# A change to a kernel

A Trainium2 kernel in raw Bass. Each change is traced through the code before it is run; then its result is given, and at the end why.

## The inputs

From the reference program:

~~~python
kernel_name = 'mk_dlrm_tower_d1_rec_r8_10e807'
~~~

The reference program's inputs, by name, type and shape:

~~~text
r_dense_features: float32 [2048, 128]
ids: int32 [2048, 26]
tbl_0: float32 [1000, 128]
tbl_1: float32 [1250, 128]
tbl_2: float32 [1250, 128]
tbl_3: float32 [125000, 128]
tbl_4: float32 [12500, 128]
tbl_5: float32 [12500, 128]
tbl_6: float32 [1250, 128]
tbl_7: float32 [1000, 128]
tbl_8: float32 [12500, 128]
tbl_9: float32 [1250, 128]
tbl_10: float32 [1250, 128]
tbl_11: float32 [1250, 128]
tbl_12: float32 [1250, 128]
tbl_13: float32 [1250, 128]
tbl_14: float32 [12500, 128]
tbl_15: float32 [1000, 128]
tbl_16: float32 [1000, 128]
tbl_17: float32 [1250, 128]
tbl_18: float32 [1250, 128]
tbl_19: float32 [1250, 128]
tbl_20: float32 [12500, 128]
tbl_21: float32 [1000, 128]
tbl_22: float32 [1250, 128]
tbl_23: float32 [1250, 128]
tbl_24: float32 [12500, 128]
tbl_25: float32 [1000, 128]
W_top1: float32 [607, 512]
b_top1: float32 [512]
W_top2: float32 [512, 256]
b_top2: float32 [256]
W_top3: float32 [256, 1]
~~~

## The kernel

This version passes the check below.

~~~python
import concourse.bass as bass
from concourse import mybir
from contextlib import ExitStack
F32 = mybir.dt.float32
BF16 = mybir.dt.bfloat16
F16 = mybir.dt.float16
I32 = mybir.dt.int32
ACT = mybir.ActivationFunctionType
ALU = mybir.AluOpType
P = 128
TABLES = 26
VECS = TABLES + 1
SLOTS = 32
SHIFTS = (VECS - 1) // 2
PAIRS = VECS * SHIFTS
VECS_PER_CHUNK = 9
CHUNKS = VECS // VECS_PER_CHUNK
CHUNK = VECS_PER_CHUNK * SHIFTS
QUADS = P // 4
STATIONARY = 3 * SLOTS + VECS
PER_FILL = 4
FILLS = QUADS // PER_FILL
PICKED = [0, 7, 15, 16, 21]
ROWS = 1000
PARTS = 8
ROWS_PER_PART = ROWS // PARTS
SPLIT = 3
GATHERED = [f for f in range(TABLES) if f not in PICKED]
DENSE = len(GATHERED)
ORDER = [*GATHERED, TABLES, *PICKED]
GROUP = 4
GROUPS = [list(range(g, min(g + GROUP, DENSE + 1))) for g in range(0, DENSE + 1, GROUP)]
NG = len(GROUPS)
NP = len(PICKED)
PICK_USES = [(NP + 1) // 2, NP // 2]
EARLY = 2
SPLIT_ORDER = [*range(EARLY, NP), *range(EARLY)]
FOLD_GROUPS, L1_GROUPS, L2_GROUPS, REST_GROUPS = (0, 1), (2,), (3,), range(4, NG)
L1_GAP, TURN_GAP, PLACE_GAP, GRAM_GAP = range(4)
GAPS = 4
TURN_GAP_AFTER = 1
L2_AFTER = 3
PICKS = NP * PARTS * SPLIT
PICK_SHARES = [10, 10, 16]
PICK_SHARES.append(PICKS // 2 - sum(PICK_SHARES))
PICK_AT = [sum((PICK_SHARES * 2)[:k]) for k in range(2 * GAPS + 1)]
PICK_AT_FIRST = [0, 0, PARTS * SPLIT, PARTS * SPLIT, 2 * PARTS * SPLIT, *PICK_AT[GAPS + 1:]]
def pick_range(i, s, gap):
    at = PICK_AT_FIRST if isinstance(i, int) and i == 0 else PICK_AT
    return at[s * GAPS + gap], at[s * GAPS + gap + 1]
def picks_complete(i, s, *gaps):
    per_table = PARTS * SPLIT
    return [k for gap in gaps for k in range(NP)
            if pick_range(i, s, gap)[0] < (k + 1) * per_table <= pick_range(i, s, gap)[1]]
def onehots_built(k, n):
    return n if k < EARLY else n + 1
def picks_done(k, n):
    return n * PICK_USES[k % 2] + k // 2
def groups_of(i):
    if isinstance(i, int) and i == 0:
        return [*GROUPS[:-1], [*GROUPS[-1], *range(DENSE + 1, DENSE + 1 + EARLY)]]
    return GROUPS
def pair_rows():
    rows = []
    for v in range(VECS):
        for k in range(1, SHIFTS + 1):
            a, b = sorted((ORDER[v], ORDER[(v + k) % VECS]))
            if b == TABLES:
                rows.append(P + a)
            else:
                rows.append(P + TABLES + a * TABLES - a * (a + 1) // 2 + b - a - 1)
    return rows
def dlrm_tower(nc, dense, ids, picked_ids, tables, w1_pairs, w1_dense, b1, w2, b2, w3, eye, row_of, out):
    B = dense.shape[0]
    TILES = B // P
    ROUNDS = TILES // 2
    WIDE = 2 * P
    H1, H2 = w2.shape
    M1 = H1 // P
    dense_v = dense.rearrange("(p t) d -> p t d", t=TILES)
    ids_v = ids.rearrange("(p t) f -> p t f", t=TILES)
    out_v = out.rearrange("(p t) o -> p (t o)", t=TILES)
    ctx = ExitStack()
    with ctx:
        def sb(name, shape, dt=F32):
            return ctx.enter_context(nc.sbuf_tensor(name, shape, dt))
        def pb(name, shape):
            return ctx.enter_context(nc.psum_tensor(name, shape, F32))
        def sem(name):
            return ctx.enter_context(nc.semaphore(name))
        ident = sb("ident", [P, P])
        rowid = sb("rowid", [ROWS_PER_PART, PARTS])
        w1p = sb("w1p", [CHUNK, CHUNKS, H1])
        w1d2 = sb("w1d2", [P, 2, H1])
        w1d = sb("w1d", [P, H1])
        w2s = sb("w2s", [P, M1, H2])
        b1s = sb("b1s", [P, M1])
        b2s = sb("b2s", [P, H2])
        w3s = sb("w3s", [P, H2])
        idx = [sb(f"idx{s}", [P, TABLES], I32) for s in range(2)]
        rows = [sb(f"rows{s}", [P, DENSE + 1 + EARLY, P]) for s in range(2)]
        vecs = [sb(f"vecs{s}", [P, P, SLOTS]) for s in range(2)]
        blocks = sb("blocks", [P, QUADS, VECS])
        dots = sb("dots", [P, VECS + SHIFTS, SLOTS])
        packed = sb("packed", [P, PAIRS])
        pairs = sb("pairs", [CHUNK, CHUNKS, P])
        h1 = sb("h1", [P, M1, P])
        z2 = sb("z2", [P, H2])
        weighted = sb("weighted", [P, H2])
        y = sb("y", [P, TILES])
        idb = sb("idb", [ROWS_PER_PART, NP, WIDE], I32)
        idh = sb("idh", [ROWS_PER_PART, NP, WIDE], F16)
        onehot = [sb(f"onehot{k}", [ROWS_PER_PART, PARTS, WIDE], BF16) for k in range(NP)]
        parts = [sb(f"parts{k}", [ROWS_PER_PART, PARTS, SPLIT, P], BF16) for k in range(NP)]
        picks = sb("picks", [P, NP, WIDE])
        table = [sb(f"table{k}", [ROWS_PER_PART, PARTS, P]) for k in range(NP)]
        rest = [sb(f"rest{k}", [ROWS_PER_PART, PARTS, P]) for k in range(2)]
        def shifted_of(first, last):
            flat = dots[:, :, :].rearrange("p a b -> p (a b)")
            return bass.AP(tensor=flat.tensor, offset=flat.offset + SLOTS + first * (SLOTS + 1),
                           ap=[list(flat.ap[0]), [SLOTS + 1, last - first], [SLOTS, SHIFTS]])
        turned = [pb(f"turned{b}", [P, GROUP, P]) for b in range(2)]
        gram = [pb(f"gram{b}", [P, 512]) for b in range(2)]
        picked = [pb(f"picked{b}", [P, 512]) for b in range(2)]
        small = pb("small", [P, 512])
        pre1 = pb("pre1", [P, M1, P])
        pairs_ps = small[0:CHUNK, 0:CHUNKS * P].rearrange("p (c s) -> p c s", c=CHUNKS)
        pre2 = small[:, 0:H2]
        final_pairs0 = gram[1][0:CHUNK, 0:P]
        final_pre1 = [pre1[:, 0, :], picked[0][:, 0:P], picked[1][:, 0:P], turned[1][:, 0, :]]
        eye_landed = sem("eye_landed")
        rowid_landed = sem("rowid_landed")
        weights_landed = sem("weights_landed")
        table_landed = [sem(f"table_landed{k}") for k in range(NP)]
        first_kept = sem("first_kept")
        second_kept = sem("second_kept")
        rest_left = sem("rest_left")
        last_kept = sem("last_kept")
        early_ids_landed = sem("early_ids_landed")
        late_ids_landed = sem("late_ids_landed")
        ids_cast = sem("ids_cast")
        onehot_ready = [sem(f"onehot_ready{k}") for k in range(NP)]
        picked_full = [sem(f"picked_full{b}") for b in range(2)]
        picked_kept = [sem(f"picked_kept{b}") for b in range(2)]
        placed = sem("placed")
        idx_landed = [sem(f"idx_landed{s}") for s in range(2)]
        dense_landed = [sem(f"dense_landed{s}") for s in range(2)]
        rows_landed = [[sem(f"rows_landed{s}_{g}") for g in range(NG)] for s in range(2)]
        extra_landed = [sem(f"extra_landed{s}") for s in range(2)]
        rows_used = [sem(f"rows_used{s}") for s in range(2)]
        gathers_begun = sem("gathers_begun")
        w1d_summed = sem("w1d_summed")
        pads_zeroed = sem("pads_zeroed")
        blocks_zeroed = sem("blocks_zeroed")
        turned_full = [sem(f"turned_full{b}") for b in range(2)]
        turned_kept = [sem(f"turned_kept{b}") for b in range(2)]
        gram_full = [sem(f"gram_full{b}") for b in range(2)]
        gram_kept = [sem(f"gram_kept{b}") for b in range(2)]
        dots_ready = sem("dots_ready")
        packed_ready = sem("packed_ready")
        pairs_full = sem("pairs_full")
        pairs_kept = sem("pairs_kept")
        pre1_full = sem("pre1_full")
        h1_ready = sem("h1_ready")
        pre2_full = sem("pre2_full")
        z2_ready = sem("z2_ready")
        y_ready = sem("y_ready")
        stored = sem("stored")
        WEIGHT_DMAS = 6
        LATE = NP - EARLY
        def upper_half(t):
            return t[:, :, :].bitcast(BF16).rearrange("p c (d h) -> p c d h", h=2)[:, :, :, 1]
        def load_picked_ids(eng, first, last, r, landed):
            src = picked_ids[first:last, r, :]
            src = bass.AP(tensor=src.tensor, offset=src.offset, ap=[[0, ROWS_PER_PART]] + [list(a) for a in src.ap])
            eng.dma_start(idb[:, first:last, :], src).then_inc(landed, 16)
        def on_all(v):
            return bass.AP(tensor=v.tensor, offset=v.offset, ap=[[0, P], list(v.ap[0])])
        block = ctx.enter_context(nc.Block())
        @block.sync
        def _(sp):
            def load_tile(i, s):
                sp.wait_ge(rows_used[s], i + 1)
                sp.dma_start(idx[s][:, :], ids_v[:, i * 2 + s, :]).then_inc(idx_landed[s], 16)
                sp.dma_start(rows[s][:, DENSE, :], dense_v[:, i * 2 + s, :]).then_inc(dense_landed[s], 16)
            def load_table(k):
                src = tables[PICKED[k]].rearrange("(p c) d -> p c d", c=PARTS)
                sp.dma_start(table[k][:, :, :], src).then_inc(table_landed[k], 16)
            def round_(i, builds_early):
                sp.wait_ge(onehot_ready[NP - 1], onehots_built(NP - 1, i))
                load_picked_ids(sp, EARLY, NP, i + 1, late_ids_landed)
                if builds_early:
                    sp.wait_ge(onehot_ready[EARLY - 1], onehots_built(EARLY - 1, i + 1))
                    load_picked_ids(sp, 0, EARLY, i + 2, early_ids_landed)
                load_tile(i + 1, 0)
                load_tile(i + 1, 1)
            load_tile(0, 0)
            load_table(SPLIT_ORDER[0])
            sp.dma_start(rowid[:, :], row_of).then_inc(rowid_landed, 16)
            load_picked_ids(sp, EARLY, NP, 0, late_ids_landed)
            for k in SPLIT_ORDER[1:]:
                load_table(k)
            load_picked_ids(sp, 0, EARLY, 1, early_ids_landed)
            sp.dma_start(ident[:, :], eye).then_inc(eye_landed, 16)
            load_tile(0, 1)
            sp.dma_start(w1d2[:, :, :], w1_dense.rearrange("(a p) n -> p a n", a=2)).then_inc(weights_landed, 16)
            sp.dma_start(w1p[:, :, :], w1_pairs.rearrange("(c p) n -> p c n", c=CHUNKS)).then_inc(weights_landed, 16)
            sp.dma_start(w2s[:, :, :], w2.rearrange("(c p) n -> p c n", p=P)).then_inc(weights_landed, 16)
            with nc.allow_non_contiguous_dma(reason="a few hundred words, once"):
                sp.dma_start(b1s[:, :], b1.rearrange("(c p) -> p c", p=P)).then_inc(weights_landed, 16)
            sp.dma_start(b2s[:, :], on_all(b2)).then_inc(weights_landed, 16)
            sp.dma_start(w3s[:, :], on_all(w3.rearrange("n o -> (n o)"))).then_inc(weights_landed, 16)
            with sp.Fori(0, ROUNDS - 2) as i:
                round_(i, True)
            round_(ROUNDS - 2, False)
            sp.wait_ge(y_ready, TILES)
            sp.dma_start(out_v, y[:, :]).then_inc(stored, 16)
            sp.wait_ge(stored, 16)
        @block.gpsimd
        def _(pool):
            for free in (*rows_used, *turned_kept, *gram_kept, *picked_kept, dots_ready):
                pool.sem_inc(free, 1)
            def round_(i):
                for s in range(2):
                    pool.wait_ge(idx_landed[s], (i + 1) * 16)
                    pool.sem_inc(gathers_begun, 1)
                    for g, group in enumerate(GROUPS):
                        for v in group:
                            if v != DENSE:
                                f = ORDER[v]
                                pool.indirect_dma_start(
                                    rows[s][:, v, :], None, tables[f],
                                    bass.IndirectOffsetOnAxis(ap=idx[s][:, f:f + 1], axis=0),
                                ).then_inc(rows_landed[s][g], 16)
                    for v in groups_of(i)[-1][len(GROUPS[-1]):]:
                        f = ORDER[v]
                        pool.indirect_dma_start(
                            rows[s][:, v, :], None, tables[f],
                            bass.IndirectOffsetOnAxis(ap=idx[s][:, f:f + 1], axis=0),
                        ).then_inc(extra_landed[s], 16)
            round_(0)
            with pool.Fori(1, ROUNDS) as i:
                round_(i)
        def keep_turned(eng, copy, i, s, bank, groups=range(NG)):
            for g, group in enumerate(groups_of(i)):
                r = s * NG + g
                if r % 2 == bank and g in groups:
                    eng.wait_ge(turned_full[bank], i * NG + (r // 2 + 1))
                    dst = vecs[s][:, :, group[0]:group[-1] + 1].rearrange("p (q j) v -> p v j q", j=4)
                    src = turned[bank][:, 0:len(group), :].rearrange("p v (j q) -> p v j q", j=4)
                    copy(dst, src).then_inc(turned_kept[bank], 1)
        def keep_gram(eng, copy, i, s, quadrants):
            for n in range(FILLS):
                eng.wait_ge(gram_full[n % 2], i * FILLS + (s * FILLS // 2 + n // 2 + 1))
                if n == 0:
                    eng.wait_ge(dots_ready, i * 2 + (1 + s))
                for j in quadrants:
                    src = gram[n % 2][32 * j:32 * j + VECS, 0:PER_FILL * 4 * VECS]
                    src = src.rearrange("p (q j v) -> p q j v", j=4, v=VECS)[:, :, j, :]
                    last = copy(blocks[32 * j:32 * j + VECS, n * PER_FILL:(n + 1) * PER_FILL, :], src)
                last.then_inc(gram_kept[n % 2], 1)
        @block.scalar
        def _(act):
            def split_first(at):
                k = SPLIT_ORDER[at]
                act.wait_ge(table_landed[k], 16)
                nc.scalar.copy(parts[k][:, :, 0, :], upper_half(table[k])).then_inc(first_kept, 1)
            def split_second(at):
                k = SPLIT_ORDER[at]
                act.wait_ge(rest_left, at + 1)
                nc.scalar.copy(parts[k][:, :, 1, :], upper_half(rest[at % 2])).then_inc(second_kept, 1)
            def keep_picked(k, n):
                b = k % 2
                act.wait_ge(picked_full[b], picks_done(k, n))
                if not (isinstance(n, int) and n == 0):
                    act.wait_ge(placed, n * 2)
                nc.scalar.copy(picks[:, k, :], picked[b][:, 0:WIDE]).then_inc(picked_kept[b], 1)
            def place(i, s):
                first = len(groups_of(i)[-1]) - len(GROUPS[-1])
                dst = vecs[s][:, :, DENSE + 1 + first:VECS].rearrange("p (q j) v -> p v j q", j=4)
                src = picks[:, first:NP, s * P:(s + 1) * P].rearrange("p v (j q) -> p v j q", j=4)
                nc.scalar.copy(dst, src).then_inc(placed, 1)
            def relu_h1(tiles):
                act.wait_ge(pre1_full, tiles + 1)
                for m in range(M1):
                    nc.scalar.activation(h1[:, m, :], pre1[:, m, :], ACT.Relu,
                                         bias=b1s[:, m:m + 1]).then_inc(h1_ready, 1)
            def place_both(i, s, picks_next):
                if s == 0:
                    for b in range(2):
                        act.wait_ge(picked_kept[b], i * PICK_USES[b] + PICK_USES[b])
                    place(i, 0)
                elif picks_next:
                    keep_complete(i, s, L1_GAP, TURN_GAP)
                keep_gram(act, nc.scalar.copy, i, s, (0, 1))
                if s == 0:
                    place(i, 1)
            def keep_complete(i, s, *gaps):
                for k in picks_complete(i, s, *gaps):
                    keep_picked(k, i + 1)
            def pack(i, s):
                act.wait_ge(dots_ready, i * 2 + (1 + s + 1))
                nc.scalar.copy(packed[:, :].rearrange("p (v k) -> p v k", k=SHIFTS),
                               shifted_of(0, VECS)).then_inc(packed_ready, 1)
            def keep_pairs(i, s):
                act.wait_ge(pairs_full, i * 2 + (s + 1))
                nc.scalar.copy(pairs[:, :, :], pairs_ps).then_inc(pairs_kept, 1)
            def slot(i, s, picks_next):
                relu_h1(i * 2 + (s - 1))
                keep_turned(act, nc.scalar.copy, i, s, 1)
                place_both(i, s, picks_next)
                if picks_next:
                    keep_complete(i, s, *((L1_GAP, TURN_GAP) if s == 0 else ()), PLACE_GAP)
                pack(i, s)
                if picks_next:
                    keep_complete(i, s, GRAM_GAP)
                keep_pairs(i, s)
            def first_slot():
                for at in range(LATE):
                    split_first(at)
                    split_second(at)
                    if 1 <= at:
                        keep_picked(SPLIT_ORDER[at - 1], 0)
                keep_turned(act, nc.scalar.copy, 0, 0, 1, (1,))
                split_first(LATE)
                keep_picked(SPLIT_ORDER[LATE - 1], 0)
                split_first(LATE + 1)
                split_second(LATE)
                keep_turned(act, nc.scalar.copy, 0, 0, 1, range(2, NG))
                for b in range(2):
                    act.wait_ge(picked_kept[b], PICK_USES[b])
                place(0, 0)
                act.wait_ge(blocks_zeroed, 1)
                split_second(LATE + 1)
                keep_gram(act, nc.scalar.copy, 0, 0, (0, 1))
                place(0, 1)
                keep_complete(0, 0, TURN_GAP)
                pack(0, 0)
                keep_complete(0, 0, GRAM_GAP)
                keep_pairs(0, 0)
                act.wait_ge(weights_landed, 16 * WEIGHT_DMAS)
            def last_slot(i):
                keep_turned(act, nc.scalar.copy, i, 1, 1, FOLD_GROUPS)
                keep_turned(act, nc.scalar.copy, i, 1, 1, L1_GROUPS)
                relu_h1(TILES - 2)
                keep_turned(act, nc.scalar.copy, i, 1, 1, L2_GROUPS)
                keep_turned(act, nc.scalar.copy, i, 1, 1, REST_GROUPS)
                keep_gram(act, nc.scalar.copy, i, 1, (0, 1))
                act.wait_ge(dots_ready, TILES + 1)
                by_vec = packed[:, :].rearrange("p (v k) -> p v k", k=SHIFTS)
                nc.scalar.copy(by_vec[:, 0:VECS_PER_CHUNK, :], shifted_of(0, VECS_PER_CHUNK)).then_inc(packed_ready, 1)
                act.wait_ge(dots_ready, TILES + 2)
                nc.scalar.copy(by_vec[:, VECS_PER_CHUNK:VECS, :],
                               shifted_of(VECS_PER_CHUNK, VECS)).then_inc(packed_ready, 1)
                act.wait_ge(pairs_full, TILES)
                nc.scalar.copy(pairs[:, 0, :], final_pairs0).then_inc(pairs_kept, 1)
                act.wait_ge(pairs_full, TILES + 1)
                nc.scalar.copy(pairs[:, 1:CHUNKS, :], pairs_ps[:, 1:CHUNKS, :]).then_inc(pairs_kept, 1)
                for m in range(M1):
                    act.wait_ge(pre1_full, TILES - 1 + (m + 1))
                    nc.scalar.activation(h1[:, m, :], final_pre1[m], ACT.Relu,
                                         bias=b1s[:, m:m + 1]).then_inc(h1_ready, 1)
            first_slot()
            slot(0, 1, True)
            with act.Fori(1, ROUNDS - 1) as i:
                for s in range(2):
                    slot(i, s, True)
            slot(ROUNDS - 1, 0, False)
            last_slot(ROUNDS - 1)
        @block.vector
        def _(dve):
            for s in range(2):
                nc.vector.memset(vecs[s][:, :, VECS:SLOTS], 0.0).then_inc(pads_zeroed, 1)
            nc.vector.memset(blocks[:, :, :], 0.0).then_inc(blocks_zeroed, 1)
            def split(at):
                k = SPLIT_ORDER[at]
                dve.wait_ge(table_landed[k], 16)
                if at >= 2:
                    dve.wait_ge(second_kept, at - 1)
                    dve.wait_ge(last_kept, at - 1)
                nc.vector.tensor_tensor(rest[at % 2][:, :, :], table[k][:, :, :], upper_half(table[k]),
                                        ALU.subtract).then_inc(rest_left, 1)
                dve.wait_ge(rest_left, at + 1)
                nc.vector.tensor_tensor(parts[k][:, :, 2, :], rest[at % 2][:, :, :], upper_half(rest[at % 2]),
                                        ALU.subtract).then_inc(last_kept, 1)
            def build(k, n, landed, casts):
                dve.wait_ge(landed, onehots_built(k, n) * 16)
                if not (isinstance(n, int) and n == (1 if k < EARLY else 0)):
                    dve.wait_ge(picked_full[k % 2], picks_done(k, n - 1))
                nc.vector.tensor_copy(idh[:, k, :], idb[:, k, :]).then_inc(ids_cast, 1)
                dve.wait_ge(ids_cast, casts + 1)
                for c in range(PARTS):
                    last = nc.vector.tensor_scalar(onehot[k][:, c, :], idh[:, k, :], rowid[:, c:c + 1], None,
                                                   ALU.is_equal)
                last.then_inc(onehot_ready[k], 1)
            def builds(i, s, first, last, picks_next, builds_early):
                if s == 0 and picks_next:
                    for k in range(EARLY + first, EARLY + last):
                        build(k, i + 1, late_ids_landed, i * NP + (NP + k - EARLY))
                if s == 1 and builds_early:
                    for k in range(first, last):
                        build(k, i + 2, early_ids_landed, i * NP + (NP + LATE + k))
            by_vec = blocks[:, :, :].rearrange("p q v -> p v q")
            def keep_blocks(i, s):
                keep_gram(dve, nc.vector.tensor_copy, i, s, (2, 3))
                for b in range(2):
                    dve.wait_ge(gram_kept[b], i * (2 * FILLS) + (1 + (s + 1) * FILLS))
            def fold():
                nc.vector.transpose(dots[:, 0:VECS, :], by_vec)
                nc.vector.transpose(dots[:, VECS:VECS + SHIFTS, :], by_vec[:, 0:SHIFTS, :]).then_inc(dots_ready, 1)
            def layer3(tiles):
                dve.wait_ge(pre2_full, tiles + 1)
                if not (isinstance(tiles, int) and tiles == 0):
                    dve.wait_ge(y_ready, tiles)
                nc.vector.tensor_tensor(z2[:, :], pre2, b2s[:, :], ALU.add).then_inc(z2_ready, 1)
                dve.wait_ge(z2_ready, tiles + 1)
                nc.vector.scalar_tensor_tensor(weighted[:, :], z2[:, :], 0.0, w3s[:, :], ALU.max, ALU.mult,
                                               accum_out=y[:, bass.ds(tiles, 1)]).then_inc(y_ready, 1)
            def slot(i, s, picks_next, builds_early):
                keep_turned(dve, nc.vector.tensor_copy, i, s, 0, (0,))
                builds(i, s, 0, 1, picks_next, builds_early)
                keep_turned(dve, nc.vector.tensor_copy, i, s, 0, range(1, NG))
                layer3(i * 2 + (s - 1))
                keep_blocks(i, s)
                fold()
                builds(i, s, 1, LATE if s == 0 else EARLY, picks_next, builds_early)
            def first_slot():
                for at, k in enumerate(SPLIT_ORDER[:LATE]):
                    build(k, 0, late_ids_landed, at)
                    split(at)
                keep_turned(dve, nc.vector.tensor_copy, 0, 0, 0, (0,))
                build(0, 1, early_ids_landed, LATE)
                keep_turned(dve, nc.vector.tensor_copy, 0, 0, 0, (2,))
                split(LATE)
                build(1, 1, early_ids_landed, LATE + 1)
                dve.wait_ge(weights_landed, 16 * WEIGHT_DMAS)
                nc.vector.tensor_tensor(w1d[:, :], w1d2[:, 0, :], w1d2[:, 1, :], ALU.add).then_inc(w1d_summed, 1)
                keep_turned(dve, nc.vector.tensor_copy, 0, 0, 0, range(4, NG))
                split(LATE + 1)
                dve.wait_ge(blocks_zeroed, 1)
                keep_blocks(0, 0)
                fold()
                builds(0, 0, 0, LATE, True, True)
            def last_slot(i):
                for groups in (FOLD_GROUPS, L1_GROUPS, L2_GROUPS):
                    keep_turned(dve, nc.vector.tensor_copy, i, 1, 0, groups)
                layer3(TILES - 2)
                keep_turned(dve, nc.vector.tensor_copy, i, 1, 0, REST_GROUPS)
                keep_blocks(i, 1)
                first = VECS_PER_CHUNK + SHIFTS
                nc.vector.transpose(dots[:, 0:first, :], by_vec[:, 0:first, :]).then_inc(dots_ready, 1)
                nc.vector.transpose(dots[:, first:VECS, :], by_vec[:, first:VECS, :])
                nc.vector.transpose(dots[:, VECS:VECS + SHIFTS, :], by_vec[:, 0:SHIFTS, :]).then_inc(dots_ready, 1)
                layer3(TILES - 1)
            dve.wait_ge(rowid_landed, 16)
            first_slot()
            slot(0, 1, True, True)
            with dve.Fori(1, ROUNDS - 2) as i:
                for s in range(2):
                    slot(i, s, True, True)
            for s in range(2):
                slot(ROUNDS - 2, s, True, False)
            slot(ROUNDS - 1, 0, False, False)
            last_slot(ROUNDS - 1)
        @block.tensor
        def _(pe):
            def pick(n, first, last):
                for at in range(first, last):
                    k, (a, c) = at // (PARTS * SPLIT), divmod(at % (PARTS * SPLIT), PARTS)
                    b = k % 2
                    begins, ends = at % (PARTS * SPLIT) == 0, (at + 1) % (PARTS * SPLIT) == 0
                    if begins:
                        pe.wait_ge(onehot_ready[k], onehots_built(k, n))
                        pe.wait_ge(picked_kept[b], picks_done(k, n))
                    if c == 0 and isinstance(n, int) and n == (1 if k < EARLY else 0):
                        pe.wait_ge((first_kept, second_kept, last_kept)[a], SPLIT_ORDER.index(k) + 1)
                    product = nc.tensor.matmul(picked[b][:, 0:WIDE], parts[k][:, c, a, :], onehot[k][:, c, :],
                                               start=begins, stop=ends)
                    if ends:
                        product.then_inc(picked_full[b], 1)
            def layer1(tiles, s):
                pe.wait_ge(pairs_kept, tiles + 1)
                dense_t = vecs[s][:, :, DENSE].rearrange("p (q j) -> p j q", j=4)
                for m in range(M1):
                    nc.tensor.matmul(pre1[:, m, :], w1d[:, m * P:(m + 1) * P], dense_t,
                                     start=True, stop=False)
                    for c in range(CHUNKS):
                        last = nc.tensor.matmul(pre1[:, m, :], w1p[:, c, m * P:(m + 1) * P], pairs[:, c, :],
                                                start=False, stop=(c == CHUNKS - 1))
                last.then_inc(pre1_full, 1)
            def layer2(tiles):
                for c in range(M1):
                    pe.wait_ge(h1_ready, tiles * M1 + (c + 1))
                    last = nc.tensor.matmul(pre2, h1[:, c, :], w2s[:, c, :], start=(c == 0), stop=(c == M1 - 1))
                last.then_inc(pre2_full, 1)
            def turn(i, s, groups=range(NG)):
                for g in groups:
                    group = groups_of(i)[g]
                    r = s * NG + g
                    n = sum(v != DENSE for v in GROUPS[g])
                    if n:
                        pe.wait_ge(rows_landed[s][g], i * (16 * n) + 16 * n)
                    if len(group) > len(GROUPS[g]):
                        pe.wait_ge(extra_landed[s], 16 * EARLY)
                    if DENSE in group:
                        pe.wait_ge(dense_landed[s], i * 16 + 16)
                    pe.wait_ge(turned_kept[r % 2], i * NG + (1 + r // 2))
                    for k, v in enumerate(group):
                        last = nc.tensor.transpose(turned[r % 2][:, k, :], rows[s][:, v, :], ident[:, :])
                    last.then_inc(turned_full[r % 2], 1)
            def grams(i, s):
                for b in range(2):
                    used = len([r for r in range((s + 1) * NG) if r % 2 == b])
                    pe.wait_ge(turned_kept[b], i * NG + (1 + used))
                pe.wait_ge(placed, i * 2 + (s + 1))
                four = vecs[s][:, :, :].rearrange("p (q j) v -> p q j v", j=4)
                for n in range(FILLS):
                    pe.wait_ge(gram_kept[n % 2], i * (2 * FILLS) + (1 + s * FILLS + n // 2 * 2))
                    for k in range(PER_FILL):
                        q = n * PER_FILL + k
                        last = nc.tensor.matmul(
                            gram[n % 2][0:STATIONARY, k * 4 * VECS:(k + 1) * 4 * VECS],
                            four[:, q, :, :].rearrange("p j v -> p (j v)")[:, 0:STATIONARY],
                            four[:, q, :, 0:VECS],
                            start=True, stop=True)
                        if q == 0:
                            last.then_inc(rows_used[s], 1)
                    last.then_inc(gram_full[n % 2], 1)
            def turn_pairs(i, s):
                pe.wait_ge(packed_ready, i * 2 + (s + 1))
                if s == 1 or not isinstance(i, int) or i > 0:
                    pe.wait_ge(z2_ready, i * 2 + s)
                for c in range(CHUNKS):
                    last = nc.tensor.transpose(pairs_ps[:, c, :], packed[:, c * CHUNK:(c + 1) * CHUNK], ident[:, :])
                last.then_inc(pairs_full, 1)
            def gap(i, s, g):
                pick(i + 1, *pick_range(i, s, g))
            def slot(i, s, picks_next, turns_last=False):
                last_tile = i * 2 + (s - 1)
                first = isinstance(i, int) and i == 0
                if picks_next and not first:
                    gap(i, s, L1_GAP)
                layer1(last_tile, 1 - s)
                if picks_next and first:
                    gap(i, s, L1_GAP)
                turn(i, s, range(TURN_GAP_AFTER + 1))
                if picks_next:
                    gap(i, s, TURN_GAP)
                turn(i, s, range(TURN_GAP_AFTER + 1, L2_AFTER + 1))
                layer2(last_tile)
                turn(i, s, range(L2_AFTER + 1, NG))
                if picks_next:
                    gap(i, s, PLACE_GAP)
                grams(i, s)
                if picks_next:
                    gap(i, s, GRAM_GAP)
                if turns_last:
                    turn(i, 1, FOLD_GROUPS)
                turn_pairs(i, s)
            def first_slot():
                pick(0, EARLY * PARTS * SPLIT, (NP - 1) * PARTS * SPLIT)
                pe.wait_ge(eye_landed, 16)
                turn(0, 0, (0,))
                pick(0, (NP - 1) * PARTS * SPLIT, PICKS)
                turn(0, 0, (1, 2, 3))
                gap(0, 0, TURN_GAP)
                turn(0, 0, range(4, NG))
                pe.wait_ge(pads_zeroed, 2)
                grams(0, 0)
                gap(0, 0, GRAM_GAP)
                turn_pairs(0, 0)
                pe.wait_ge(weights_landed, 16 * WEIGHT_DMAS)
                pe.wait_ge(w1d_summed, 1)
            def last_slot(i):
                turn(i, 1, L1_GROUPS)
                layer1(TILES - 2, 0)
                turn(i, 1, L2_GROUPS)
                layer2(TILES - 2)
                turn(i, 1, REST_GROUPS)
                grams(i, 1)
                dense_t = vecs[1][:, :, DENSE].rearrange("p (q j) -> p j q", j=4)
                for m in range(M1):
                    nc.tensor.matmul(final_pre1[m], w1d[:, m * P:(m + 1) * P], dense_t, start=True, stop=False)
                pe.wait_ge(packed_ready, TILES)
                nc.tensor.transpose(final_pairs0, packed[:, 0:CHUNK], ident[:, :]).then_inc(pairs_full, 1)
                pe.wait_ge(packed_ready, TILES + 1)
                pe.wait_ge(z2_ready, TILES - 1)
                for c in range(1, CHUNKS):
                    last = nc.tensor.transpose(pairs_ps[:, c, :], packed[:, c * CHUNK:(c + 1) * CHUNK], ident[:, :])
                last.then_inc(pairs_full, 1)
                pe.wait_ge(pairs_kept, TILES)
                for m in range(M1):
                    nc.tensor.matmul(final_pre1[m], w1p[:, 0, m * P:(m + 1) * P], pairs[:, 0, :],
                                     start=False, stop=False)
                pe.wait_ge(pairs_kept, TILES + 1)
                for m in range(M1):
                    for c in range(1, CHUNKS):
                        last = nc.tensor.matmul(final_pre1[m], w1p[:, c, m * P:(m + 1) * P], pairs[:, c, :],
                                                start=False, stop=(c == CHUNKS - 1))
                    last.then_inc(pre1_full, 1)
                layer2(TILES - 1)
            first_slot()
            slot(0, 1, True)
            with pe.Fori(1, ROUNDS - 1) as i:
                for s in range(2):
                    slot(i, s, True)
            slot(ROUNDS - 1, 0, False, turns_last=True)
            last_slot(ROUNDS - 1)
def kernel(**inputs):
    import numpy as _np
    import concourse.bacc as _bacc
    from concourse import mybir as _mybir
    from concourse.bass_utils import run_bass_kernel_spmd as _run
    x = {name: _np.asarray(a) for name, a in inputs.items()}
    w1 = x["W_top1"]
    given = {"dense": x["r_dense_features"], "ids": x["ids"]}
    given |= {f"table{f}": x[f"tbl_{f}"] for f in range(TABLES)}
    rounds = x["ids"].shape[0] // (2 * P)
    given["picked_ids"] = x["ids"][:, PICKED].reshape(P, rounds, 2, NP).transpose(3, 1, 2, 0).reshape(NP, rounds, 2 * P)
    given |= {"w1_pairs": w1[_np.array(pair_rows())],
              "w1_dense": _np.concatenate([w1[:P], w1[-P:]]),
              "b1": x["b_top1"], "w2": x["W_top2"], "b2": x["b_top2"], "w3": x["W_top3"],
              "eye": _np.eye(P, dtype=_np.float32),
              "row_of": _np.arange(ROWS, dtype=_np.float32).reshape(ROWS_PER_PART, PARTS)}
    nc = _bacc.Bacc("TRN2", target_bir_lowering=False, num_devices=1)
    aps, arrays = {}, {}
    for name, a in given.items():
        a = _np.ascontiguousarray(a)
        arrays[f"in_{name}"] = a
        aps[name] = nc.dram_tensor(f"in_{name}", a.shape, _mybir.dt.from_np(a.dtype), kind="ExternalInput").ap()
    out = nc.dram_tensor("out_y", (x["ids"].shape[0], 1), _mybir.dt.float32, kind="ExternalOutput").ap()
    dlrm_tower(nc, aps["dense"], aps["ids"], aps["picked_ids"], [aps[f"table{f}"] for f in range(TABLES)], aps["w1_pairs"],
               aps["w1_dense"], aps["b1"], aps["w2"], aps["b2"], aps["w3"], aps["eye"], aps["row_of"],
               out)
    r = _run(nc, [arrays], core_ids=[0])
    return r.results[0]["out_y"]
~~~

## The check

Each version is built for the chip and then run in the instruction-level simulator with its race detector on. The run must end, and the outputs must be finite and agree with the reference within bounds. A version can fail by a data race, a semaphore race, a deadlock, NaN or inf, wrong values, a read of memory that it has not written, or a refusal by the build. The simulator fills memory that was never written with NaN and refuses most reads of bytes that still belong to an earlier tile. The race detector takes semaphore waits and drains, with what follows from them, as order. Queue order serves between TensorE's matmuls and transposes, except in the row-tile case below; on another engine it does not order a compute instruction's write after an earlier compute instruction's read, whatever the distance. It also counts as data races, when nothing orders them, two engines on one PSUM bank and 32-partition quadrant, reads included; two matmuls from different row tiles of one tiling mode into one bank and quadrant; and two Pool instructions in which different Q7 cores both read or both write the same 16 partitions, the cores being counted from each operand's start partition. A wait on an engine's compute instruction covers its earlier compute instructions. Most reads of SBUF or PSUM bytes last written under another tensor's name are refused, padding included.

## Change 1, to the kernel above

~~~diff
--- before.py
+++ after.py
@@ -20,7 +20,8 @@
 STATIONARY = 3 * SLOTS + VECS
 PER_FILL = 4
 FILLS = QUADS // PER_FILL
-PICKED = [0, 7, 15, 16, 21]
+PICKED = [25, 0, 7, 15, 16, 21]
+HALF = 0
 ROWS = 1000
 PARTS = 8
 ROWS_PER_PART = ROWS // PARTS
@@ -32,19 +33,20 @@
 GROUPS = [list(range(g, min(g + GROUP, DENSE + 1))) for g in range(0, DENSE + 1, GROUP)]
 NG = len(GROUPS)
 NP = len(PICKED)
+WIDTHS = [P if k == HALF else 2 * P for k in range(NP)]
 PICK_USES = [(NP + 1) // 2, NP // 2]
-EARLY = 2
+EARLY = 3
 SPLIT_ORDER = [*range(EARLY, NP), *range(EARLY)]
-FOLD_GROUPS, L1_GROUPS, L2_GROUPS, REST_GROUPS = (0, 1), (2,), (3,), range(4, NG)
+PICKS_MISSING = [(EARLY + 1) // 2, EARLY // 2]
+FOLD_GROUPS, L1_GROUPS, L2_GROUPS, REST_GROUPS = (0, 1), (2,), (3,), (5, 4)
 L1_GAP, TURN_GAP, PLACE_GAP, GRAM_GAP = range(4)
 GAPS = 4
 TURN_GAP_AFTER = 1
 L2_AFTER = 3
 PICKS = NP * PARTS * SPLIT
-PICK_SHARES = [10, 10, 16]
-PICK_SHARES.append(PICKS // 2 - sum(PICK_SHARES))
-PICK_AT = [sum((PICK_SHARES * 2)[:k]) for k in range(2 * GAPS + 1)]
-PICK_AT_FIRST = [0, 0, PARTS * SPLIT, PARTS * SPLIT, 2 * PARTS * SPLIT, *PICK_AT[GAPS + 1:]]
+PICK_SHARES = [24, 10, 20, 24] + [10, 10, 22, 24]
+PICK_AT = [sum(PICK_SHARES[:k]) for k in range(2 * GAPS + 1)]
+PICK_AT_FIRST = [0, 0, PARTS * SPLIT, PARTS * SPLIT, 2 * PARTS * SPLIT, 80, 96, 120, PICKS]
 def pick_range(i, s, gap):
     at = PICK_AT_FIRST if isinstance(i, int) and i == 0 else PICK_AT
     return at[s * GAPS + gap], at[s * GAPS + gap + 1]
@@ -55,11 +57,13 @@
 def onehots_built(k, n):
     return n if k < EARLY else n + 1
 def picks_done(k, n):
-    return n * PICK_USES[k % 2] + k // 2
-def groups_of(i):
+    return n * PICK_USES[k % 2] + (k // 2 + 1 - PICKS_MISSING[k % 2])
+def picked_but_gathered(i, s):
     if isinstance(i, int) and i == 0:
-        return [*GROUPS[:-1], [*GROUPS[-1], *range(DENSE + 1, DENSE + 1 + EARLY)]]
-    return GROUPS
+        return EARLY
+    return HALF + 1 if s == 0 else 0
+def groups_of(i, s):
+    return [*GROUPS[:-1], [*GROUPS[-1], *range(DENSE + 1, DENSE + 1 + picked_but_gathered(i, s))]]
 def pair_rows():
     rows = []
     for v in range(VECS):
@@ -110,7 +114,7 @@
         y = sb("y", [P, TILES])
         idb = sb("idb", [ROWS_PER_PART, NP, WIDE], I32)
         idh = sb("idh", [ROWS_PER_PART, NP, WIDE], F16)
-        onehot = [sb(f"onehot{k}", [ROWS_PER_PART, PARTS, WIDE], BF16) for k in range(NP)]
+        onehot = [sb(f"onehot{k}", [ROWS_PER_PART, PARTS, WIDTHS[k]], BF16) for k in range(NP)]
         parts = [sb(f"parts{k}", [ROWS_PER_PART, PARTS, SPLIT, P], BF16) for k in range(NP)]
         picks = sb("picks", [P, NP, WIDE])
         table = [sb(f"table{k}", [ROWS_PER_PART, PARTS, P]) for k in range(NP)]
@@ -232,7 +236,7 @@
                                     rows[s][:, v, :], None, tables[f],
                                     bass.IndirectOffsetOnAxis(ap=idx[s][:, f:f + 1], axis=0),
                                 ).then_inc(rows_landed[s][g], 16)
-                    for v in groups_of(i)[-1][len(GROUPS[-1]):]:
+                    for v in groups_of(i, s)[-1][len(GROUPS[-1]):]:
                         f = ORDER[v]
                         pool.indirect_dma_start(
                             rows[s][:, v, :], None, tables[f],
@@ -242,7 +246,7 @@
             with pool.Fori(1, ROUNDS) as i:
                 round_(i)
         def keep_turned(eng, copy, i, s, bank, groups=range(NG)):
-            for g, group in enumerate(groups_of(i)):
+            for g, group in enumerate(groups_of(i, s)):
                 r = s * NG + g
                 if r % 2 == bank and g in groups:
                     eng.wait_ge(turned_full[bank], i * NG + (r // 2 + 1))
@@ -274,9 +278,9 @@
                 act.wait_ge(picked_full[b], picks_done(k, n))
                 if not (isinstance(n, int) and n == 0):
                     act.wait_ge(placed, n * 2)
-                nc.scalar.copy(picks[:, k, :], picked[b][:, 0:WIDE]).then_inc(picked_kept[b], 1)
+                nc.scalar.copy(picks[:, k, WIDE - WIDTHS[k]:WIDE], picked[b][:, 0:WIDTHS[k]]).then_inc(picked_kept[b], 1)
             def place(i, s):
-                first = len(groups_of(i)[-1]) - len(GROUPS[-1])
+                first = picked_but_gathered(i, s)
                 dst = vecs[s][:, :, DENSE + 1 + first:VECS].rearrange("p (q j) v -> p v j q", j=4)
                 src = picks[:, first:NP, s * P:(s + 1) * P].rearrange("p v (j q) -> p v j q", j=4)
                 nc.scalar.copy(dst, src).then_inc(placed, 1)
@@ -288,7 +292,7 @@
             def place_both(i, s, picks_next):
                 if s == 0:
                     for b in range(2):
-                        act.wait_ge(picked_kept[b], i * PICK_USES[b] + PICK_USES[b])
+                        act.wait_ge(picked_kept[b], i * PICK_USES[b] + (1 + PICK_USES[b] - PICKS_MISSING[b]))
                     place(i, 0)
                 elif picks_next:
                     keep_complete(i, s, L1_GAP, TURN_GAP)
@@ -328,7 +332,7 @@
                 split_second(LATE)
                 keep_turned(act, nc.scalar.copy, 0, 0, 1, range(2, NG))
                 for b in range(2):
-                    act.wait_ge(picked_kept[b], PICK_USES[b])
+                    act.wait_ge(picked_kept[b], 1 + PICK_USES[b] - PICKS_MISSING[b])
                 place(0, 0)
                 act.wait_ge(blocks_zeroed, 1)
                 split_second(LATE + 1)
@@ -338,6 +342,8 @@
                 pack(0, 0)
                 keep_complete(0, 0, GRAM_GAP)
                 keep_pairs(0, 0)
+                split_first(LATE + 2)
+                split_second(LATE + 2)
                 act.wait_ge(weights_landed, 16 * WEIGHT_DMAS)
             def last_slot(i):
                 keep_turned(act, nc.scalar.copy, i, 1, 1, FOLD_GROUPS)
@@ -387,10 +393,11 @@
                 dve.wait_ge(landed, onehots_built(k, n) * 16)
                 if not (isinstance(n, int) and n == (1 if k < EARLY else 0)):
                     dve.wait_ge(picked_full[k % 2], picks_done(k, n - 1))
-                nc.vector.tensor_copy(idh[:, k, :], idb[:, k, :]).then_inc(ids_cast, 1)
+                picked_for = slice(WIDE - WIDTHS[k], WIDE)
+                nc.vector.tensor_copy(idh[:, k, picked_for], idb[:, k, picked_for]).then_inc(ids_cast, 1)
                 dve.wait_ge(ids_cast, casts + 1)
                 for c in range(PARTS):
-                    last = nc.vector.tensor_scalar(onehot[k][:, c, :], idh[:, k, :], rowid[:, c:c + 1], None,
+                    last = nc.vector.tensor_scalar(onehot[k][:, c, :], idh[:, k, picked_for], rowid[:, c:c + 1], None,
                                                    ALU.is_equal)
                 last.then_inc(onehot_ready[k], 1)
             def builds(i, s, first, last, picks_next, builds_early):
@@ -440,6 +447,8 @@
                 dve.wait_ge(blocks_zeroed, 1)
                 keep_blocks(0, 0)
                 fold()
+                build(2, 1, early_ids_landed, LATE + 2)
+                split(LATE + 2)
                 builds(0, 0, 0, LATE, True, True)
             def last_slot(i):
                 for groups in (FOLD_GROUPS, L1_GROUPS, L2_GROUPS):
@@ -474,7 +483,7 @@
                         pe.wait_ge(picked_kept[b], picks_done(k, n))
                     if c == 0 and isinstance(n, int) and n == (1 if k < EARLY else 0):
                         pe.wait_ge((first_kept, second_kept, last_kept)[a], SPLIT_ORDER.index(k) + 1)
-                    product = nc.tensor.matmul(picked[b][:, 0:WIDE], parts[k][:, c, a, :], onehot[k][:, c, :],
+                    product = nc.tensor.matmul(picked[b][:, 0:WIDTHS[k]], parts[k][:, c, a, :], onehot[k][:, c, :],
                                                start=begins, stop=ends)
                     if ends:
                         product.then_inc(picked_full[b], 1)
@@ -495,13 +504,13 @@
                 last.then_inc(pre2_full, 1)
             def turn(i, s, groups=range(NG)):
                 for g in groups:
-                    group = groups_of(i)[g]
+                    group = groups_of(i, s)[g]
                     r = s * NG + g
                     n = sum(v != DENSE for v in GROUPS[g])
                     if n:
                         pe.wait_ge(rows_landed[s][g], i * (16 * n) + 16 * n)
                     if len(group) > len(GROUPS[g]):
-                        pe.wait_ge(extra_landed[s], 16 * EARLY)
+                        pe.wait_ge(extra_landed[s], i * 16 + 16 * EARLY)
                     if DENSE in group:
                         pe.wait_ge(dense_landed[s], i * 16 + 16)
                     pe.wait_ge(turned_kept[r % 2], i * NG + (1 + r // 2))
@@ -576,11 +585,13 @@
                 layer1(TILES - 2, 0)
                 turn(i, 1, L2_GROUPS)
                 layer2(TILES - 2)
-                turn(i, 1, REST_GROUPS)
-                grams(i, 1)
+                turn(i, 1, REST_GROUPS[:1])
+                pe.wait_ge(turned_kept[1], i * NG + (1 + NG))
                 dense_t = vecs[1][:, :, DENSE].rearrange("p (q j) -> p j q", j=4)
                 for m in range(M1):
                     nc.tensor.matmul(final_pre1[m], w1d[:, m * P:(m + 1) * P], dense_t, start=True, stop=False)
+                turn(i, 1, REST_GROUPS[1:])
+                grams(i, 1)
                 pe.wait_ge(packed_ready, TILES)
                 nc.tensor.transpose(final_pairs0, packed[:, 0:CHUNK], ident[:, :]).then_inc(pairs_full, 1)
                 pe.wait_ge(packed_ready, TILES + 1)
~~~

### Trace

1. Hunks in order.
- `PICKED` grows to six tables with table 25 first; `HALF = 0`.
- `WIDTHS`, `EARLY = 3`, `PICKS_MISSING`, `REST_GROUPS = (5, 4)`, new `PICK_SHARES` and `PICK_AT_FIRST`.
- `picks_done`, `picked_but_gathered`, `groups_of(i, s)`.
- `onehot[0]` narrowed to 128 columns.
- Pool's extra gathers and `keep_turned` take `(i, s)`.
- `keep_picked`, `place`, and the two `picked_kept` waits before `place` are recounted.
- ACT and DVE `first_slot` gain split `LATE + 2`; DVE gains `build(2, 1)`.
- `build` casts a slice of `idh`; the pick matmul is narrowed.
- `extra_landed` wait gains `i * 16`.
- PE `last_slot`: the dense half of layer 1 moves before group 4 and `grams`.

2. Shapes. GATHERED has 20 tables, so DENSE = 20, groups are [0-3], [4-7], [8-11], [12-15], [16-19], [20], and NG = 6. Three extras make the last group four wide, which is GROUP. NP = 6, LATE = 3, PICKS = 144. `rows` stays 21 + 3 = 24 vectors. Growth elsewhere is about 14.5 KiB per partition: one table 4, parts 6, onehot net 2, picks 1, ids 1.5. With H2 taken as 256, the total is near 195 KiB against about 208 usable, so space is not the failure.

3. Extra gathers. `extra_landed[0]` receives 48 in round 0 and 16 each later round (`HALF + 1` = 1 gather). The wait is `i * 16 + 48`: 48, 64, 80. For s = 1, later rounds have no extra and no wait. Group 5 has n = 0, so no wait on `rows_landed` is needed there. Counts agree.

4. Is the unwritten lower half of `picks[:, 0, :]` ever read? `keep_picked(0, n)` writes columns 128-255 only. `place(i, 0)` begins at column index 1 (index 3 in round 0), and `place(i, 1)` for i ≥ 1 reads 128-255. `idh` is written and read over that same upper slice for k = 0. Never read unwritten.

5. `picks_done`. PICK_USES = [3, 3], PICKS_MISSING = [2, 1]. Round 0 picks 3 (bank 1), 4 (bank 0), 5 (bank 1): values 1, 1, 2, the true full counts. Round 1: k = 0 gives 2, k = 1 gives 3, k = 2 gives 3, k = 3 gives 4, k = 4 gives 4, k = 5 gives 5. As a wait on `picked_kept`, which Pool starts at 1, the same number means that the bank's previous use has been kept. The waits before `place` give 3i + 2 and 3i + 3, one above the last full counts of the round. Consistent.

6. First slot. `build(2, 1, ..., LATE + 2)` has 5 casts before it: three late, then k = 0 and 1. The following `builds` start at cast 6 = NP. `split(5)` waits for `second_kept` ≥ 4 and `last_kept` ≥ 4, which frees `rest[1]` from split 3. ACT's `split_second(5)` waits `rest_left` 6. PE needs `first_kept` ≥ 6 for k = 2 in slot (0, 1), after `layer1`; neither ACT nor DVE needs that pick before supplying the split. It closes.

7. Round 0's picks for n = 1, from `[0, 0, 24, 24, 48, 80, 96, 120, 144]`. Slot 0: TURN does k = 0, GRAM does k = 1. ACT's `first_slot` keeps both. Slot 1: L1 spans 48-80, so k = 2 begins at 48 with `picked_kept[0]` ≥ 3, met by the kept k = 0; k = 3 begins at 72 with `picked_kept[1]` ≥ 4, met by k = 1. PLACE begins k = 4 at 96, needing `picked_kept[0]` ≥ 4, hence k = 2 kept. ACT runs `keep_complete(i, s, L1_GAP, TURN_GAP)` before `keep_gram` for s = 1, so this is supplied before PE's `grams`. GRAM's k = 5 needs k = 3 kept, done in the same call. Round 0 proceeds.

8. Steady rounds. `PICK_AT` = [0, 24, 34, 54, 78, 88, 98, 120, 144], and the last entry equals PICKS. Slot 0: L1 0-24, TURN 24-34, PLACE 34-54, GRAM 54-78. The old cumulative values were 10, 20, 36, 60, so k = 2 (first product 48) then began in GRAM; now it begins in PLACE. Can it begin there?

9. Take i = 1, s = 0, n = 2. PE: k = 0 at L1 waits `picked_kept[0]` ≥ picks_done(0, 2) = 6 - 1 = 5: initial 1, plus k = 4 of n = 0, plus k = 0, 2, 4 of n = 1, total 5. Met. k = 1 at product 24 waits `picked_kept[1]` ≥ 6: initial 1, plus 3 and 5 of n = 0, plus 1, 3, 5 of n = 1, total 6. Met. At product 48 in PLACE, k = 2 waits `picked_kept[0]` ≥ picks_done(2, 2) = 6 + 0 = 6, which needs k = 0 of n = 2 to be kept.

10. Who supplies the sixth? Only `keep_picked(0, 2)` on ACT. In `slot(1, 0, True)` ACT runs `relu_h1`, `keep_turned`, then `place_both`, whose s = 0 arm is `place(i, 0)`, then `keep_gram(act, ..., (0, 1))`, then `place(i, 1)`. `keep_complete` with L1, TURN and PLACE comes only after `place_both` returns. Moreover, `keep_picked` waits `placed` ≥ n * 2 = 4, and the fourth increment is `place(1, 1)`, again after `keep_gram`.

11. Can `keep_gram` finish before PE passes PLACE? Its first line waits `gram_full[0]` ≥ 1 * 8 + 0 + 1 = 9. Round 0's two slots raise `gram_full[0]` four times each, total 8. The ninth comes from `grams(1, 0)`, and PE's slot reads `gap(i, s, PLACE_GAP)` followed by `grams(i, s)`. PE waits for ACT's keep; ACT waits for PE's grams. Neither other engine increments `picked_kept[0]` beyond Pool's initial one. The cycle is closed, at real values 5 < 6 and 8 < 9.

12. Is that trip reached? `pe.Fori(1, ROUNDS - 1)` and ACT's matching loop run i = 1; DVE's `Fori(1, ROUNDS - 2)` presupposes at least four rounds. PE's waits are issued in program order, so `grams` cannot overtake the blocked pick.

13. `last_slot`, briefly. Group 5 goes to `turned[1]`; `turned_kept[1]` ≥ i * 6 + 7 covers ACT's sixth copy, so `vecs[1][:, :, 20]` is written and `turned[1]` is free for `final_pre1[3]`. `layer2(TILES - 2)` has waited for all of `h1`, freeing `pre1`; the picked banks were kept before `placed`, on which slot 0's `grams` waited. Group 4 uses `turned[0]`. No fault there.

14. Weighing: the recounts, halved widths and moved dense products hold. The pick shares, however, put the start of k = 2 ahead of `grams`, while its bank's release lies behind `grams` on ACT. This depends on no timing and precedes any output. The forecast is a hang in round 1, slot 0.

Verdict before the run: it deadlocks (chance of passing: 4 in 100).

### Result

The version deadlocked.

~~~text
DeadlockException: Deadlock detected!
simulate(): machine quiescent with 17 timeline(s) still parked — deadlock:
  Core 0: PE waits for ACT, ACT waits for PE.
  The program has branches, so an instruction said to be still to come may never run.
  Core 0: PE is stuck at I-2126 (Matmult, kernel.py:486): picked_kept0 (Sem124) is 5 and must be >= 6. ACT I-641 (TensorCopy, kernel.py:281) would add 1, but comes 23 instructions after I-599, where ACT is stuck; 2 more instructions would add to it.
  Core 0: ACT is stuck at I-599 (RegisterAlu, just before kernel.py:264): gram_full0 (Sem155) is 8 and must be >= 9. PE I-2145 (Matmult, kernel.py:530) would add 1, but comes 13 instructions after I-2126, where PE is stuck; 15 more instructions would add to it.
  Core 0: SP is stuck at I-2689 (FusedRegOps, just before kernel.py:188
~~~

## Trying a fix

Steps 8 to 11 found this: PE's `picked_kept0` at 5 against 6 is the wait that begins k = 2, and ACT's `gram_full0` at 8 against 9 is `keep_gram`. Slot 0's first three shares must sum to at most 48.

~~~diff
--- before.py
+++ after.py
@@ -45,5 +45,5 @@
 L2_AFTER = 3
 PICKS = NP * PARTS * SPLIT
-PICK_SHARES = [24, 10, 20, 24] + [10, 10, 22, 24]
+PICK_SHARES = [24, 10, 14, 30] + [10, 10, 22, 24]
 PICK_AT = [sum(PICK_SHARES[:k]) for k in range(2 * GAPS + 1)]
 PICK_AT_FIRST = [0, 0, PARTS * SPLIT, PARTS * SPLIT, 2 * PARTS * SPLIT, 80, 96, 120, PICKS]
~~~

The boundaries become 0, 24, 34, 48, 78, so k = 2 begins after `grams`. ACT can then finish `keep_gram`, place and keep k = 0. Product 72 needs k = 1, kept before `pack`. Slot 1's boundaries stay: 88, 98, 120, 144. No sum or memory size changes. The remaining risk is a race or wrong count in later rounds or the reordered `last_slot`, unseen behind the hang; recounting its waits shows none. Chance of passing: 88 in 100.

The patched version passed the check.

The run confirms that round 1 and `last_slot` complete; nothing was run on a chip. The patch cures the cycle and adds no wait. It gives up products 48 to 53 ahead of `grams` in slot 0. "Must" holds only for ACT's printed order: moving `place(i, 1)` and slot 0's `keep_complete` before `keep_gram` would also break this cycle. "No sum" holds for the slot totals 78 and 66; the boundary 54 became 48.

## Why change 1 failed

Each engine meets its semaphore waits in program order, which the code and the message show. Before change 1 the cumulative shares 10, 20, 36, 60 started k = 2 in `GRAM_GAP`, so PE had issued `grams` before it needed the bank. A chip would hang likewise (not run); the Trainium skill's debugging-hangs page lists unsatisfiable semaphore waits as a cause of hangs.

The trace in hindsight. Steps 8 to 11 decided it, and they hold. Step 10 also saw the second obstacle, `placed` ≥ 4; in the patched version `place(1, 1)` still follows `keep_gram`, but PE now issues `grams` without waiting for either.

Step 2's space total rests on H2 = 256, and step 12 on the number of rounds; both follow from the printed input shapes. The first run settles that the build accepted the space and that round 1 was reached. The recounts of steps 3 to 7 and the moved dense products of step 13 also stand in the patched version, which runs to its end.

To carry over. When the shares of interleaved work are moved between gaps, find for each item that begins in a gap which engine releases its bank, and check that this engine can reach the release without needing, directly or through another engine, work that the waiting engine issues after that wait.
